# Rescheduling across engines: ternary-weight preparation and layer-norm statistics in the prepare phase, rotary and softmax steps in the attention phase

A Trainium2 kernel in raw Bass, reviewed for correctness before it was run.

## The reference

~~~python
import numpy as np
import jax
import jax.numpy as jnp
def _softmax(x, axis=-1):
    return jax.nn.softmax(x, axis=axis)
def _gelu(x):
    return jax.nn.gelu(x, approximate=True)
def _silu(x):
    return jax.nn.silu(x)
def _sigmoid(x):
    return jax.nn.sigmoid(x)
def _layernorm(x, axis=-1, eps=1e-05):
    m = jnp.mean(x, axis=axis, keepdims=True)
    v = jnp.var(x, axis=axis, keepdims=True)
    return (x - m) / jnp.sqrt(v + eps)
def _scatter_add(tgt, idx, src, axis=0):
    return tgt.at[idx].add(src)
def _segment_sum(src, seg, n):
    return jax.ops.segment_sum(src, seg, n)
kernel_name = 'mk_prb_d1_jaxref_r4_5a2ba7'
def setup_inputs(seed: int=0):
    np.random.seed(seed)
    _w = jnp.asarray
    def _L0_attn_setup():
        import jax, jax.numpy as jnp
        import numpy as np
        DIM = 512
        N_HEADS = 16
        KV_RANK = 128
        NOPE = 128
        ROPE = 64
        VDIM = 128
        QK_HEAD = NOPE + ROPE
        THETA = 10000.0
        EPS = 1e-06
        SCALE = QK_HEAD ** (-0.5)
        NEG_INF = -1e+30
        def precompute_freqs(seq_len, head_dim, theta=THETA):
            freqs = 1.0 / theta ** (np.arange(0, head_dim, 2, dtype=np.float32) / head_dim)
            ang = np.outer(np.arange(seq_len, dtype=np.float32), freqs)
            return (jnp.asarray(np.cos(ang)), jnp.asarray(np.sin(ang)))
        def apply_rope(x, cos, sin):
            x2 = x.reshape(*x.shape[:-1], -1, 2)
            x0, x1 = (x2[..., 0], x2[..., 1])
            c = cos[None, :, None, :]
            s = sin[None, :, None, :]
            r0 = x0 * c - x1 * s
            r1 = x0 * s + x1 * c
            return jnp.stack([r0, r1], axis=-1).reshape(x.shape)
        def rmsnorm(x, w, eps=EPS):
            rms = jnp.sqrt(jnp.mean(x * x, axis=-1, keepdims=True) + eps)
            return x / rms * w
        key = jax.random.key(seed)
        ks = jax.random.split(key, 5)
        B, S = (2, 512)
        sc = lambda n: 1.0 / np.sqrt(n)
        return {'x': jax.random.normal(ks[0], (B, S, DIM), jnp.float32), 'wq': jax.random.normal(ks[1], (N_HEADS * QK_HEAD, DIM), jnp.float32) * sc(DIM), 'wkv_a': jax.random.normal(ks[2], (KV_RANK + ROPE, DIM), jnp.float32) * sc(DIM), 'wkv_b': jax.random.normal(ks[3], (N_HEADS * (NOPE + VDIM), KV_RANK), jnp.float32) * sc(KV_RANK), 'wo': jax.random.normal(ks[4], (DIM, N_HEADS * VDIM), jnp.float32) * sc(N_HEADS * VDIM), 'kv_norm_w': jnp.ones((KV_RANK,), jnp.float32)}
    _L0_attn_in = _L0_attn_setup()
    def _L0_ffn_setup():
        import jax, jax.numpy as jnp
        import numpy as np
        B, S, D_IN, D_OUT = (4, 512, 512, 512)
        EPS = 1e-10
        key = jax.random.key(seed)
        kx, kw, kb = jax.random.split(key, 3)
        x = jax.random.normal(kx, (B, S, D_IN), dtype=jnp.float32)
        weight = jax.random.normal(kw, (D_OUT, D_IN), dtype=jnp.float32) * 0.02
        bias = jax.random.normal(kb, (D_OUT,), dtype=jnp.float32) * 0.02
        return {'x': x, 'weight': weight, 'bias': bias}
    _L0_ffn_in = _L0_ffn_setup()
    _d = {'L0_attn_x': _L0_attn_in['x'], 'L0_attn_wq': _L0_attn_in['wq'], 'L0_attn_wkv_a': _L0_attn_in['wkv_a'], 'L0_attn_wkv_b': _L0_attn_in['wkv_b'], 'L0_attn_wo': _L0_attn_in['wo'], 'L0_attn_kv_norm_w': _L0_attn_in['kv_norm_w'], 'L0_ffn_weight': _L0_ffn_in['weight'], 'L0_ffn_bias': _L0_ffn_in['bias']}
    _x0 = _d['L0_attn_x']
    _d['L0_attn_x'] = jax.random.normal(jax.random.fold_in(jax.random.key(seed), 1), (1, 2048, 512), dtype=_x0.dtype)
    del _x0
    return _d
def reference(L0_attn_x, L0_attn_wq, L0_attn_wkv_a, L0_attn_wkv_b, L0_attn_wo, L0_attn_kv_norm_w, L0_ffn_weight, L0_ffn_bias):
    def _L0_attn_ref(x, wq, wkv_a, wkv_b, wo, kv_norm_w):
        import jax, jax.numpy as jnp
        import numpy as np
        DIM = 512
        N_HEADS = 16
        KV_RANK = 128
        NOPE = 128
        ROPE = 64
        VDIM = 128
        QK_HEAD = NOPE + ROPE
        THETA = 10000.0
        EPS = 1e-06
        SCALE = QK_HEAD ** (-0.5)
        NEG_INF = -1e+30
        def precompute_freqs(seq_len, head_dim, theta=THETA):
            freqs = 1.0 / theta ** (np.arange(0, head_dim, 2, dtype=np.float32) / head_dim)
            ang = np.outer(np.arange(seq_len, dtype=np.float32), freqs)
            return (jnp.asarray(np.cos(ang)), jnp.asarray(np.sin(ang)))
        def apply_rope(x, cos, sin):
            x2 = x.reshape(*x.shape[:-1], -1, 2)
            x0, x1 = (x2[..., 0], x2[..., 1])
            c = cos[None, :, None, :]
            s = sin[None, :, None, :]
            r0 = x0 * c - x1 * s
            r1 = x0 * s + x1 * c
            return jnp.stack([r0, r1], axis=-1).reshape(x.shape)
        def rmsnorm(x, w, eps=EPS):
            rms = jnp.sqrt(jnp.mean(x * x, axis=-1, keepdims=True) + eps)
            return x / rms * w
        B, S, _ = x.shape
        cos, sin = precompute_freqs(S, ROPE)
        q = (x @ wq.T).reshape(B, S, N_HEADS, QK_HEAD)
        q_nope, q_pe = (q[..., :NOPE], q[..., NOPE:])
        q_pe = apply_rope(q_pe, cos, sin)
        kv = x @ wkv_a.T
        kv_lat, k_pe = (kv[..., :KV_RANK], kv[..., KV_RANK:])
        k_pe = apply_rope(k_pe[:, :, None, :], cos, sin)[:, :, 0, :]
        wkv_b_h = wkv_b.reshape(N_HEADS, NOPE + VDIM, KV_RANK)
        q_lat = jnp.einsum('bshd,hdc->bshc', q_nope, wkv_b_h[:, :NOPE])
        kv_cache = rmsnorm(kv_lat, kv_norm_w)
        scores = (jnp.einsum('bshc,btc->bsht', q_lat, kv_cache) + jnp.einsum('bshr,btr->bsht', q_pe, k_pe)) * SCALE
        causal = jnp.tril(jnp.ones((S, S), bool))
        scores = jnp.where(causal[None, :, None, :], scores, NEG_INF)
        attn = jax.nn.softmax(scores, axis=-1)
        out_lat = jnp.einsum('bsht,btc->bshc', attn, kv_cache)
        out = jnp.einsum('bshc,hdc->bshd', out_lat, wkv_b_h[:, NOPE:])
        return out.reshape(B, S, N_HEADS * VDIM) @ wo.T
    def _L0_ffn_ref(x, weight, bias):
        import jax, jax.numpy as jnp
        import numpy as np
        B, S, D_IN, D_OUT = (4, 512, 512, 512)
        EPS = 1e-10
        scale = jnp.mean(jnp.abs(weight))
        w_t = jnp.clip(jnp.round(weight / (scale + EPS)), -1.0, 1.0)
        w_ste = weight + jax.lax.stop_gradient(w_t * scale - weight)
        return jnp.einsum('bsi,oi->bso', x, w_ste) + bias
    x = L0_attn_x
    xn = _layernorm(x, axis=-1)
    x = x + _L0_attn_ref(xn, L0_attn_wq, L0_attn_wkv_a, L0_attn_wkv_b, L0_attn_wo, L0_attn_kv_norm_w) + _L0_ffn_ref(xn, L0_ffn_weight, L0_ffn_bias)
    return x
_drawn_inputs = setup_inputs
def setup_inputs(seed=0):
    import zlib
    import numpy as np
    out = dict(_drawn_inputs(seed))
    spreads = {'L0_attn_kv_norm_w': (1.0, 0.2)}
    factors = {'L0_ffn_bias': 3.017}
    for name, (base, spread) in spreads.items():
        noise = np.random.default_rng([zlib.crc32(name.encode()), seed]).standard_normal(out[name].shape)
        drawn = base * np.exp(spread * noise) if base else spread * noise
        out[name] = jnp.asarray(drawn.astype(out[name].dtype))
    for name, factor in factors.items():
        out[name] = (out[name] * factor).astype(out[name].dtype)
    return out
~~~

## The kernel before

This version passed the check below.

Parts that the change does not touch are left out, as marked.

~~~python
from contextlib import ExitStack
import numpy as np
import concourse.bass as bass
from concourse import mybir
ALU = mybir.AluOpType
ACT = mybir.ActivationFunctionType
AXX = mybir.AxisListType.X
F32 = mybir.dt.float32
F32R = mybir.dt.float32r
BF16 = mybir.dt.bfloat16
ENG = mybir.EngineType
P = 128
S = 2048
D = 512
H = 16
NOPE = 128
ROPE = 64
HALF = ROPE // 2
RANK = 128
VDIM = 128
QK = NOPE + ROPE
IT = D // P
CW = 512
NCH = S // CW
QB = CW // P
NT = S // P
SCALE = float(QK) ** -0.5
MASKED = -1.0e30
LN_EPS = 1e-5
RMS_EPS = 1e-6
FFN_EPS = 1e-10
LINEAR_SLOTS = {5: (0,), 6: (1,), 7: (2, 3)}
LOWEST = -3.0e38
PT_RING = 3
def need(eng, sem, value):
    if isinstance(value, int) and value <= 0:
        return
    eng.wait_ge(sem, value)
def heads_before(pos):
    j, m, p = pos
    return H * j + 2 * m + p
def tiles_before(pos):
    j, m, p = pos
    return QB * H * (j * (j + 1) // 2) + QB * (j + 1) * (2 * m + p)
def rows_before(pos):
    return QB * heads_before(pos)
def pairs_before(pos):
    j, m, p = pos
    return (H // 2) * j + m
def tiles_of(pos):
    return QB * (pos[0] + 1)
def first_of_chunk(pos):
    return isinstance(pos[1], int) and pos[1:] == (0, 0)
def first_row(pos, k):
    return max(0, k - QB * pos[0])
def rotary_unit(nxt, units):
    if nxt[2]:
        return None
    return units * 3 // 4 if first_of_chunk(nxt) else units // 2
def walk(nc, engine, step):
    def two_steps(j, m):
        step((j, m, 1), (j, m, 0), (j, m + 1, 0))
        step((j, m + 1, 0), (j, m, 1), (j, m + 1, 1))
    for j in range(NCH):
        step((j, 0, 0), (j - 1, H // 2 - 1, 1) if j else None, (j, 0, 1))
        if j == 0:
            two_steps(0, 0)
        with nc.Fori(0 if j else 1, H // 2 - 1, engines=[engine]) as m:
            two_steps(j, m)
        step((j, H // 2 - 1, 1), (j, H // 2 - 1, 0), (j + 1, 0, 0) if j + 1 < NCH else None)
    step(None, (NCH - 1, H // 2 - 1, 1), None)
def build_prepare(nc, t, keep, stored):
    with ExitStack() as ctx:
        def sb(name, shape, dt=F32):
            return ctx.enter_context(nc.sbuf_tensor(name, shape, dt))
        def ps(name, shape):
            return ctx.enter_context(nc.psum_tensor(name, shape, F32))
        def sem(name):
            return ctx.enter_context(nc.semaphore(name))
# ... lines 80 to 205 left out
        def _(sp):
            def load_head(c, k):
# ... lines 208 to 211 left out
                sp.dma_start(wo[i][:, :, :], wo_heads[h]).then_inc(s_load[i], 16)
            sp.dma_start(x_in[:, :, :], x_chunks[NCH - 1]).then_inc(s_x, 16)
            sp.dma_start(ident[:, :], t["ident"]).then_inc(s_const, 16)
            sp.dma_start(w_kva[:, :, :], t["wkv_a"].rearrange("(a p) i -> p a i", p=96)).then_inc(s_const, 16)
# ... lines 216 to 218 left out
            sp.dma_start(sinN[:, :], t["sinN"].rearrange("p n c -> p (n c)")).then_inc(s_tables, 16)
            sp.dma_start(keep["cosT"][:, :], t["cosT"][0]).then_inc(s_tables, 16)
            sp.dma_start(keep["sinT"][:, :], t["sinT"][0]).then_inc(s_tables, 16)
            def round_(c, first, more):
                d = c * -1 + (NCH - 1)
                for k in range(QB):
# ... lines 225 to 230 left out
                    if k == 0 and more:
                        sp.wait_ge(s_xhat, QB * (c + 1))
                        sp.wait_ge(s_xb, QB * (c + 1))
                        sp.dma_start(x_in[:, :, :], x_chunks[d - 1]).then_inc(s_x, 16)
                    if k == 1 and more:
                        sp.wait_ge(s_xT_l, QB * (c + 1))
# ... lines 237 to 251 left out
        def _(pool):
            def low_parts(c, k):
# ... lines 254 to 256 left out
                pool.tensor_tensor(wkb_l[i][:, :, :], wkb[i][:, :, :], wkb_h[i][:, :, :].bitcast(F32),
                                   ALU.subtract).then_inc(s_low, 1)
                pool.wait_ge(s_high, 3 * n + 2)
                pool.wait_ge(s_low, 3 * n + 1)
                pool.tensor_tensor(wqp_l[half, :], wqp[half, :], wqp_h[half, :].bitcast(F32),
                                   ALU.subtract).then_inc(s_low, 1)
                pool.wait_ge(s_high, 3 * n + 3)
                pool.wait_ge(s_low, 3 * n + 2)
                pool.tensor_tensor(wqn_l[i][:, :], wqn[i][:, :], wqn_h[i][:, :].bitcast(F32),
                                   ALU.subtract).then_inc(s_low, 1)
            def norm(c):
                need(pool, s_var, c + 1)
                pool.tensor_tensor(rstd[:, :], var_eps[:, :], minus_half[:, :], ALU.pow).then_inc(s_rstd, 1)
            def add_bias(c):
                need(pool, s_acc, QB * c)
                pool.wait_ge(s_x, 16 * (c + 1))
                for b in range(QB):
                    pool.tensor_tensor(xb[:, b, :], x_in[:, b, :], bias_all[:, :], ALU.add).then_inc(s_xb, 1)
            def rotary_key(c, b):
                n = QB * c + b
# ... lines 277 to 280 left out
                need(pool, s_kpe_h, QB * c)
                pool.tensor_tensor(roped[:, b, 0:HALF], by_cos[:, b, 0:HALF], by_sin[:, b, HALF:], ALU.subtract)
                pool.tensor_tensor(roped[:, b, HALF:], by_cos[:, b, HALF:], by_sin[:, b, 0:HALF],
                                   ALU.add).then_inc(s_roped, 1)
            def low_keys(c, b):
                n = QB * c + b
                pool.wait_ge(s_kpe_h, n + 1)
                pool.tensor_tensor(kpe[:, b, 1, :], roped[:, b, :], kpe[:, b, 0, :].bitcast(F32),
                                   ALU.subtract).then_inc(s_kpe_l, 1)
                pool.wait_ge(s_vh, n + 1)
                pool.tensor_tensor(at(keep["V_l"], c, b, RANK), lat[:, b, :], at(keep["V_h"], c, b, RANK).bitcast(F32),
                                   ALU.subtract)
            pool.memset(minus_half[:, :], -0.5).then_inc(s_ones, 1)
            pool.wait_ge(s_ones, 2)
            low_parts(0, 0)
            norm(0)
            def round_(c, first, more):
                for s in range(4 * QB):
                    if s in (4, 5, 7, 9):
                        rotary_key(c, (4, 5, 7, 9).index(s))
                    if s == 5 and first:
                        pool.wait_ge(s_bcast_out, 2)
                        pool.wait_ge(s_tern, 4)
                        add_bias(0)
                    if s in (6, 8, 10, 11):
                        low_keys(c, (6, 8, 10, 11).index(s))
                    if s == 11 and more:
                        norm(c + 1)
                    if s == 12 and more:
                        add_bias(c + 1)
                    if s % 4 == 2 and (more or s < 12):
                        low_parts(c, s // 4 + 1)
            rounds(ENG.Pool, round_)
        @block.scalar
        def _(act):
# ... lines 316 to 343 left out
            def x_high(c, b):
                if b == 0:
                    need(act, s_xT_out, 16 * c)
                act.wait_ge(s_xT, QB * c + b + 1)
                act.activation(xT[:, 0, :, b * P:(b + 1) * P], pX[b % 2][:, :, :], ACT.Copy).then_inc(s_xT_h, 1)
            def square(c, b):
# ... lines 350 to 352 left out
                act.activation(squares[:, :], pKV[b % 2][:, 0:RANK], ACT.Square,
                               accum_out=sumsq[:, b:b + 1]).then_inc(s_sumsq, 1)
            def high_keys(c, b):
                n = QB * c + b
# ... lines 357 to 361 left out
            def high_keys_transposed(c, b):
                act.wait_ge(s_kT, QB * c + b + 1)
                keys = pF[1 - b % 2]
                act.activation(at(keep["Kn_h"], c, b, P), keys[:, 0:P], ACT.Copy)
                act.activation(at(keep["Kp"], c, b, P), keys[:, P:2 * P], ACT.Copy).then_inc(s_kT_h, 1)
# ... lines 367 to 369 left out
            act.dma_start(keep["mask_f32"][:, :], t["mask"]).then_inc(s_const, 16)
            act.dma_start(w_ffn[:, :, :], t["w_ffn"].rearrange("(a p) i -> p a i", p=P)).then_inc(s_w, 16)
            act.wait_ge(s_const, 16 * 6)
            act.activation(keep["mask"][:, :], keep["mask_f32"][:, :], ACT.Copy)
            act.activation(keep["ident16"][:, :], ident[:, :], ACT.Copy)
            act.activation(order[:, :], keep["order_f32"][:, :], ACT.Copy).then_inc(s_order, 1)
            act.wait_ge(s_aT, 1)
            act.activation(kvaT_h[:, :, 0:96], pX[0][:, :, 0:96], ACT.Copy).then_inc(s_aT_h, 1)
            act.wait_ge(s_aT, 2)
            act.activation(kvaT_h[:, :, 96:128], pX[1][:, :, 0:32], ACT.Copy).then_inc(s_aT_h, 1)
            for x in range(2):
                act.activation(kvaT_h[:, :, 128 + HALF * x:128 + HALF * (x + 1)], pX[1][:, :, 32 + x:96:2],
                               ACT.Copy).then_inc(s_aT_h, 1)
            high_parts(0, 0)
            def high_linear(it):
                act.wait_ge(s_wT, it + 1)
                act.activation(ffnT_h[:, it, :], pF[it % 2][:, :], ACT.Copy).then_inc(s_wT_h, 1)
            def round_(c, first, more):
                for s in range(4 * QB):
                    if s < 4:
                        x_high(c, s)
                    if s in (4, 5, 7, 9):
                        square(c, (4, 5, 7, 9).index(s))
                    if first and s in LINEAR_SLOTS:
                        for it in LINEAR_SLOTS[s]:
                            high_linear(it)
                    if s in (6, 8, 10, 11):
                        high_keys(c, (6, 8, 10, 11).index(s))
                    if s >= 12:
                        high_keys_transposed(c, s - 12)
                    weights(c, s // 4, s % 4)
                    if s % 4 == 1 and (more or s < 12):
                        high_parts(c, s // 4 + 1)
            rounds(ENG.Activation, round_)
        @block.vector
        def _(dve):
            def normalise(c):
                dve.wait_ge(s_x, 16 * (c + 1))
                for b in range(QB):
                    dve.bn_stats(stats[:, b, :], x_in[:, b, :]).then_inc(s_stats, 4)
                dve.wait_ge(s_ones, 2)
                dve.wait_ge(s_stats, 16 * (c + 1))
                for b in range(QB):
                    dve.bn_aggr(moments[:, b, :], stats[:, b, :]).then_inc(s_moments, 1)
                dve.wait_ge(s_moments, QB * (c + 1))
                dve.tensor_scalar(var_eps[:, :], moments[:, :, 1], LN_EPS, None, ALU.add).then_inc(s_var, 1)
            def scale_x(c):
                dve.wait_ge(s_rstd, c + 1)
                need(dve, s_xT, QB * c)
                for b in range(QB):
                    dve.tensor_scalar(xhat[:, b, :], x_in[:, b, :], moments[:, b, 0:1], rstd[:, b:b + 1],
                                      ALU.subtract, ALU.mult).then_inc(s_xhat, 1)
            def x_low(c, b):
                cols = slice(b * P, (b + 1) * P)
                dve.wait_ge(s_xT_h, QB * c + b + 1)
                dve.tensor_tensor(xT[:, 1, :, cols], pX[b % 2][:, :, :], xT[:, 0, :, cols].bitcast(F32),
                                  ALU.subtract).then_inc(s_xT_l, 1)
            def linear(c, b):
                dve.wait_ge(s_ffn, QB * c + b + 1)
                dve.wait_ge(s_xb, QB * c + b + 1)
                if b == 0:
                    need(dve, s_acc_out, 16 * c)
                dve.tensor_tensor(residual[:, b, :], pF[b % 2][:, :], xb[:, b, :], ALU.add).then_inc(s_acc, 1)
            def rotary_key(c, b):
                n = QB * c + b
                rotary = pKV[b % 2][:, RANK:RANK + ROPE]
                dve.wait_ge(s_sumsq, n + 1)
                need(dve, s_roped, QB * c)
                dve.tensor_tensor(by_cos[:, b, :], rotary, at(cosN, c, b, ROPE), ALU.mult)
                dve.tensor_tensor(by_sin[:, b, :], rotary, at(sinN, c, b, ROPE), ALU.mult).then_inc(s_rot, 1)
                need(dve, s_rrms, QB * c)
                dve.tensor_scalar(ms[:, b:b + 1], sumsq[:, b:b + 1], 1.0 / RANK, RMS_EPS,
                                  ALU.mult, ALU.add).then_inc(s_ms, 1)
            def latent_row(c, b):
                dve.wait_ge(s_rrms, QB * c + b + 1)
                need(dve, s_kT, QB * c)
                dve.scalar_tensor_tensor(out=lat[:, b, :], in0=pKV[b % 2][:, 0:RANK], scalar=rrms[:, b:b + 1],
                                         in1=norm_all[:, :], op0=ALU.mult, op1=ALU.mult).then_inc(s_lat, 1)
            def low_keys_transposed(c, b):
                dve.wait_ge(s_kT_h, QB * c + b + 1)
                dve.tensor_tensor(at(keep["Kn_l"], c, b, P), pF[1 - b % 2][:, 0:P], at(keep["Kn_h"], c, b, P).bitcast(F32),
                                  ALU.subtract).then_inc(s_kT_l, 1)
            def weights(c, k, part):
                n, i = QB * c + k, k % 2
                if part == 0:
                    dve.wait_ge(s_woT_h, n + 1)
                    dve.tensor_tensor(woT_l[:, :], pW[0][:, :], woT_h[:, :].bitcast(F32),
                                      ALU.subtract).then_inc(s_woT_l, 1)
                elif part == 1:
                    dve.wait_ge(s_pe_h, n + 1)
                    dve.tensor_copy(Wp[:, 1, :, ROPE * (1 - i):ROPE * (2 - i)], pP[:, 1, :, :]).then_inc(s_pe_l, 1)
                elif part == 2:
                    dve.wait_ge(s_q_h, n + 1)
                    dve.tensor_tensor(Wq[1 - i][:, 1, :, :], pQ, Wq[1 - i][:, 0, :, :].bitcast(F32),
                                      ALU.subtract).then_inc(s_q_l, 1)
                else:
                    dve.wait_ge(s_v_h, n + 1)
                    dve.tensor_tensor(Wv[1 - i][:, 1, :], pW[1][:, :], Wv[1 - i][:, 0, :].bitcast(F32),
                                      ALU.subtract).then_inc(s_v_l, 1)
            dve.memset(ones[:, :], 1.0).then_inc(s_ones, 1)
            dve.wait_ge(s_bcast, 2)
            dve.tensor_copy(bias_all[:, :], pKV[0][:, :]).then_inc(s_bcast_out, 1)
            dve.tensor_copy(norm_all[:, :], pKV[1][:, 0:RANK]).then_inc(s_bcast_out, 1)
            normalise(0)
            dve.wait_ge(s_aT_h, 4)
            dve.tensor_tensor(kvaT_l[:, :, 0:96], pX[0][:, :, 0:96], kvaT_h[:, :, 0:96].bitcast(F32), ALU.subtract)
            dve.tensor_tensor(kvaT_l[:, :, 96:128], pX[1][:, :, 0:32], kvaT_h[:, :, 96:128].bitcast(F32),
                              ALU.subtract)
            for x in range(2):
                cols = slice(128 + HALF * x, 128 + HALF * (x + 1))
                kva_low = dve.tensor_tensor(kvaT_l[:, :, cols], pX[1][:, :, 32 + x:96:2],
                                            kvaT_h[:, :, cols].bitcast(F32), ALU.subtract)
            kva_low.then_inc(s_aT_l, 1)
            scale_x(0)
            def quantise(s):
                if s == 0:
                    dve.wait_ge(s_w, 16)
                    dve.tensor_reduce(wsum[:, 0:1], w_flat, AXX, ALU.add, apply_absolute_value=True).then_inc(s_abs, 1)
                elif s == 1:
                    dve.wait_ge(s_total, 1)
                    dve.tensor_scalar(wsum[:, 1:2], pF[1][:, 0:1], 1.0 / (D * D), None, ALU.mult).then_inc(s_thr, 1)
                    dve.wait_ge(s_thr, 1)
                    dve.tensor_scalar(wsum[:, 2:3], wsum[:, 1:2], FFN_EPS, 0.5, ALU.add, ALU.mult).then_inc(s_thr, 1)
                    dve.tensor_scalar(wsum[:, 4:5], wsum[:, 1:2], FFN_EPS, -0.5, ALU.add, ALU.mult).then_inc(s_thr, 1)
                    dve.wait_ge(s_thr, 3)
                    dve.tensor_scalar(w_pos, w_flat, wsum[:, 2:3], None, ALU.is_gt).then_inc(s_tern, 1)
                elif s == 2:
                    dve.tensor_scalar(w_neg, w_flat, wsum[:, 4:5], None, ALU.is_lt).then_inc(s_tern, 1)
                    dve.wait_ge(s_tern, 2)
                    dve.tensor_tensor(w_neg, w_pos, w_neg, ALU.subtract).then_inc(s_tern, 1)
                elif s == 3:
                    dve.wait_ge(s_tern, 3)
                    dve.scalar_tensor_tensor(out=w_pos, in0=w_neg, scalar=wsum[:, 1:2], in1=w_flat,
                                             op0=ALU.mult, op1=ALU.subtract).then_inc(s_tern, 1)
                elif s == 4:
                    dve.wait_ge(s_tern, 4)
                    dve.tensor_tensor(w_pos, w_pos, w_flat, ALU.add).then_inc(s_tern, 1)
            def low_linear(it):
                dve.wait_ge(s_wT_h, it + 1)
                dve.tensor_tensor(ffnT_l[:, it, :], pF[it % 2][:, :], ffnT_h[:, it, :].bitcast(F32),
                                  ALU.subtract).then_inc(s_wT_l, 1)
            def round_(c, first, more):
                for s in range(4 * QB):
                    if s < 4:
                        x_low(c, s)
                    if s == 4 and first:
                        dve.wait_ge(s_tables, 64)
                    if s in (5, 7, 9):
                        latent_row(c, (5, 7, 9).index(s))
                    if s in (4, 5, 7, 9):
                        rotary_key(c, (4, 5, 7, 9).index(s))
                    if first and s in LINEAR_SLOTS:
                        for it in LINEAR_SLOTS[s]:
                            low_linear(it)
                    if s in (8, 9, 10, 11):
                        linear(c, s - 8)
                    if s == 10:
                        latent_row(c, 3)
                    if s == 11 and more:
                        normalise(c + 1)
                    if s >= 12:
                        low_keys_transposed(c, s - 12)
                    weights(c, s // 4, s % 4)
                    if first:
                        quantise(s)
                    if s == 12 and more:
                        scale_x(c + 1)
            rounds(ENG.DVE, round_)
        @block.tensor
        def _(pe):
            def transpose_x(c, b):
                n = QB * c + b
                pe.wait_ge(s_xhat, n + 1)
                if b >= 2:
                    pe.wait_ge(s_xT_l, n - 1)
                for it in range(IT):
                    mm = pe.transpose(pX[b % 2][:, it, :], xhat[:, b, it * P:(it + 1) * P], ident[:, :])
                mm.then_inc(s_xT, 1)
            def product(out, b, w_h, w_l, done):
                cols = slice(b * P, (b + 1) * P)
# ... lines 550 to 577 left out
            def weights(c, k, part):
# ... lines 579 to 585 left out
                elif part == 1:
# ... lines 587 to 593 left out
                    mm.then_inc(s_pe, 1)
                elif part == 2:
                    pe.wait_ge(s_low, 3 * n + 3)
                    pe.wait_ge(s_woT_l, n + 1)
# ... lines 598 to 601 left out
                    mm.then_inc(s_q, 1)
                else:
                    pe.wait_ge(s_pe_l, n + 1)
                    for x, (a, b) in enumerate(((wkb_h, woT_h), (wkb_h, woT_l), (wkb_l, woT_h))):
                        mm = pe.matmul(pW[1][:, :], a[i][:, 1, :], b[:, :], start=(x == 0), stop=(x == 2))
                    mm.then_inc(s_v, 1)
            pe.wait_ge(s_ones, 2)
            pe.wait_ge(s_const, 16 * 6)
            pe.matmul(pKV[0][:, :], ones[0:1, :], rows[:, 0:D], start=True, stop=True).then_inc(s_bcast, 1)
            pe.matmul(pKV[1][:, 0:RANK], ones[0:1, :], rows[:, D:], start=True, stop=True).then_inc(s_bcast, 1)
            for a in range(2):
                for it in range(IT):
                    mm = pe.transpose(pX[a][:, it, 0:96], w_kva[:, a, it * P:(it + 1) * P], ident[0:96, 0:96])
                mm.then_inc(s_aT, 1)
            pe.wait_ge(s_aT_l, 1)
            pe.wait_ge(s_bcast_out, 2)
            pe.wait_ge(s_order, 1)
            def transpose_linear(it):
                if it == 0:
                    pe.wait_ge(s_tern, 5)
                need(pe, s_wT_l, it - 1)
                for a in range(IT):
                    mm = pe.transpose(pF[it % 2][:, a * P:(a + 1) * P], w_ste[:, a, it * P:(it + 1) * P],
                                      ident[:, :])
                mm.then_inc(s_wT, 1)
            def round_(c, first, more):
                for s in range(4 * QB):
                    if s < 4:
                        transpose_x(c, s)
                    if s in (4, 5, 7, 9):
                        latent(c, (4, 5, 7, 9).index(s))
                    if first and s == 1:
                        pe.wait_ge(s_abs, 1)
                        pe.matmul(pF[1][:, 0:1], ones[:, :], wsum[:, 0:1], start=True, stop=True).then_inc(s_total, 1)
                    if first and s in LINEAR_SLOTS:
                        for it in LINEAR_SLOTS[s]:
                            transpose_linear(it)
                    if first and s == 8:
                        pe.wait_ge(s_wT_l, IT)
                    if s in (8, 9, 10, 11):
                        linear(c, s - 8)
                    if s >= 12:
                        transpose_keys(c, s - 12)
                    weights(c, s // 4, s % 4)
            rounds(ENG.PE, round_)
def build_attention(nc, t, keep, stored):
    with ExitStack() as ctx:
        def sb(name, shape, dt=F32):
            return ctx.enter_context(nc.sbuf_tensor(name, shape, dt))
        def ps(name, shape=(P, 512)):
            return ctx.enter_context(nc.psum_tensor(name, list(shape), F32))
        def sem(name):
            return ctx.enter_context(nc.semaphore(name))
        xT, Wq, Wp, Wv = (keep[k] for k in ("xT", "Wq", "Wp", "Wv"))
        cosT = [keep["cosT"], sb("cosT1", [P, CW])]
        sinT = [keep["sinT"], sb("sinT1", [P, CW])]
        acc = [keep["acc0"], sb("acc1", [P, QB, D])]
# ... lines 659 to 713 left out
        def _(sp):
            def load_rotary(pos):
                sp.wait_ge(rot_projected, pairs_before(pos))
                sp.dma_start(Wp[:, :, :, :].bitcast(F32), t["wp_scr"][pos[1]]).then_inc(wp_in, 16)
            def load_q(pos):
# ... lines 719 to 723 left out
            def load_chunk(j):
                sp.wait_ge(lat_projected, H * j)
                sp.wait_ge(rot_projected, H // 2 * j)
                sp.dma_start(xT[:, :, :, :].bitcast(F32), t["xT_scr"][j]).then_inc(xT_in, 16)
            def load_tables(j):
                need(sp, rot_read, H // 2 * (j - 1))
                need(sp, result_out, 16 * (j - 1))
                sp.dma_start(cosT[j % 2][:, :], t["cosT"][j]).then_inc(tables_in, 16)
                sp.dma_start(sinT[j % 2][:, :], t["sinT"][j]).then_inc(tables_in, 16)
                sp.dma_start(acc[j % 2][:, :, :], t["acc_scr"][j]).then_inc(tables_in, 16)
            def store_chunk(j):
                sp.wait_ge(accumulated, QB * H * (j + 1))
# ... lines 736 to 767 left out
        def _(pe):
            def project_rotary(pos):
# ... lines 770 to 773 left out
                for it in range(IT):
                    mm = product(p_rot[:, :], Wp, it)
                mm.then_inc(rot_projected, 1)
            def project_latent(pos, it):
                g, p = heads_before(pos), pos[2]
# ... lines 779 to 827 left out
            def project_out(pos, i):
# ... lines 829 to 835 left out
                mm.then_inc(out_projected, 1)
            def step(cur, prev, nxt):
                units = tiles_of(cur) if cur else tiles_of(prev)
                tiles = tiles_of(prev) if prev else 0
# ... lines 840 to 864 left out
        def _(dve):
            def copy_scores(pos, u):
                j, p = pos[0], pos[2]
                i, b = u // (j + 1), u % (j + 1)
                width = P * (i + 1) if b == j else CW
                n = tiles_before(pos) + u
                dve.wait_ge(scored, n + 1)
                dve.tensor_scalar(probs[p][:, i, b * CW:b * CW + width], p_score[u % 2][:, 0:width], SCALE, LOWEST,
                                  ALU.mult, ALU.max, accum_out=part_max[p][:, i, b:b + 1]).then_inc(copied, 1)
                if b == j:
                    dve.wait_ge(copied, n + 1)
                    need(dve, exped, rows_before(pos) - QB)
                    dve.tensor_reduce(neg_max[p][:, i:i + 1], part_max[p][:, i, 0:j + 1], AXX, ALU.max,
                                      negate=True).then_inc(maxed, 1)
            def split_tile(pos, k):
                r, cols = k % PT_RING, slice(first_row(pos, k) * P, CW)
                dve.wait_ge(pT_high, tiles_before(pos) + k + 1)
                dve.tensor_tensor(pT_l[r][:, cols], p_tr[r][:, cols], pT_h[r][:, cols].bitcast(F32),
                                  ALU.subtract).then_inc(pT_split, 1)
            def rotate(pos):
                if first_of_chunk(pos):
                    need(dve, tables_in, 48 * pos[0])
                dve.wait_ge(rot_projected, pairs_before(pos) + 1)
                need(dve, rot_added, pairs_before(pos))
                dve.tensor_tensor(rot_cos[:, :], p_rot[:, :], cosT[pos[0] % 2][:, :], ALU.mult)
                for q in range(P // HALF):
                    to, of = slice(HALF * q, HALF * (q + 1)), slice(HALF * (q ^ 1), HALF * ((q ^ 1) + 1))
                    last = dve.tensor_tensor(rot_sin[to, :], p_rot[of, :], sinT[pos[0] % 2][of, :], ALU.mult)
                last.then_inc(rot_read, 1)
            def split_query(pos):
                p = pos[2]
                dve.wait_ge(q_high, heads_before(pos) + 1)
                dve.tensor_tensor(q_l[p][:, :], p_lat[:, :], q_h[p][:, :].bitcast(F32), ALU.subtract).then_inc(q_split, 1)
            def split_output(pos):
                dve.wait_ge(o_high, heads_before(pos) + 1)
                dve.tensor_tensor(o_l[:, :], p_out[:, :], o_h[:, :].bitcast(F32), ALU.subtract).then_inc(o_split, 1)
            def accumulate(pos):
                g, p = heads_before(pos), pos[2]
# ... lines 903 to 907 left out
                for i in range(QB):
                    dve.wait_ge(out_projected, QB * g + i + 1)
                    dve.scalar_tensor_tensor(out=a[:, i, :], in0=p_result[i][:, :],
                                             scalar=inv_sum[p][:, i:i + 1], in1=a[:, i, :],
                                             op0=ALU.mult, op1=ALU.add).then_inc(accumulated, 1)
            def step(cur, prev, nxt):
                units = tiles_of(cur) if cur else tiles_of(prev)
                tiles = tiles_of(prev) if prev else 0
                for u in range(units):
                    if cur:
                        copy_scores(cur, u)
                    if u < tiles:
                        split_tile(prev, u)
                    if nxt and u == rotary_unit(nxt, units):
                        rotate(nxt)
                if prev:
                    split_output(prev)
                if nxt:
                    split_query(nxt)
                if prev:
                    accumulate(prev)
            rotate((0, 0, 0))
            split_query((0, 0, 0))
            walk(nc, ENG.DVE, step)
        @block.scalar
        def _(act):
            def exp_row(pos, i):
                p, width = pos[2], P * (QB * pos[0] + i + 1)
                act.wait_ge(maxed, rows_before(pos) + i + 1)
                need(act, inverted, heads_before(pos) - 1)
                act.activation(probs[p][:, i, 0:width], probs[p][:, i, 0:width], ACT.Exp,
                               bias=neg_max[p][:, i:i + 1], scale=1.0,
                               accum_out=row_sum[p][:, i:i + 1]).then_inc(exped, 1)
            def high_tile(pos, k):
                r, cols, n = k % PT_RING, slice(first_row(pos, k) * P, CW), tiles_before(pos)
                act.wait_ge(transposed, n + k + 1)
                need(act, pv_done, n + k - PT_RING + 1 if k >= PT_RING else n)
                act.activation(pT_h[r][:, cols], p_tr[r][:, cols], ACT.Copy).then_inc(pT_high, 1)
            def high_output(pos):
# ... lines 947 to 950 left out
            def high_query(pos):
                act.wait_ge(lat_projected, heads_before(pos) + 1)
                free_query(pos)
                act.activation(q_h[pos[2]][:, :], p_lat[:, :], ACT.Copy).then_inc(q_high, 1)
            def high_rotary(pos):
                p = pos[2]
                act.wait_ge(rot_added, pairs_before(pos) + 1)
                free_query(pos)
                for half in (slice(0, ROPE), slice(ROPE, P)):
                    last = act.activation(qp_h[p][half, :], rotated[ROPE * p:ROPE * (p + 1), :], ACT.Copy)
                last.then_inc(qp_high, 1)
            def free_query(pos):
                j, m, p = pos
                if first_of_chunk(pos):
                    need(act, scored, tiles_before((j - 1, H // 2 - 1, 1)) if j else 0)
                else:
                    need(act, scored, tiles_before((j, m, 0)) if p else tiles_before((j, m - 1, 1)))
            def step(cur, prev, nxt):
                units = tiles_of(cur) if cur else tiles_of(prev)
                tiles = tiles_of(prev) if prev else 0
                for u in range(units):
                    if u < tiles:
                        high_tile(prev, u)
                    if cur and (u + 1) % (cur[0] + 1) == 0:
                        exp_row(cur, u // (cur[0] + 1))
                    if cur and cur[2] == 0 and u == 1:
                        high_rotary(nxt)
                if prev:
                    high_output(prev)
                if nxt and nxt[2] == 0:
                    high_rotary(nxt)
                if nxt:
                    high_query(nxt)
            high_rotary((0, 0, 0))
            high_query((0, 0, 0))
            walk(nc, ENG.Activation, step)
        @block.gpsimd
        def _(pool):
            def add_rotary(pos):
                pool.wait_ge(rot_read, pairs_before(pos) + 1)
                need(pool, qp_ready, 2 * heads_before(pos))
                pool.tensor_tensor(rotated[:, :], rot_cos[:, :], rot_sin[:, :], ALU.add).then_inc(rot_added, 1)
            def low_rotary(pos):
                p = pos[2]
                own = slice(ROPE * p, ROPE * (p + 1))
                pool.wait_ge(qp_high, heads_before(pos) + 1)
                if p:
                    pool.wait_ge(qp_ready, 2 * heads_before(pos))
                else:
                    pool.wait_ge(rot_added, pairs_before(pos) + 1)
                pool.tensor_tensor(qp_l[p][0:ROPE, :], rotated[own, :], qp_h[p][own, :].bitcast(F32),
                                   ALU.subtract).then_inc(qp_ready, 1)
                pool.wait_ge(qp_ready, 2 * heads_before(pos) + 1)
                pool.tensor_tensor(qp_l[p][ROPE:P, :], rotated[own, :], qp_h[p][own, :].bitcast(F32),
                                   ALU.subtract).then_inc(qp_ready, 1)
            def step(cur, prev, nxt):
                if nxt and nxt[2] == 0:
                    add_rotary(nxt)
# ... lines 1009 to 1013 left out
def build(nc, t):
    with ExitStack() as ctx:
        def sb(name, shape, dt=F32):
            return ctx.enter_context(nc.sbuf_tensor(name, shape, dt))
# ... lines 1018 to 1036 left out
        stored = {k: ctx.enter_context(nc.semaphore(f"{k}_stored")) for k in ("xT", "acc", "wp")}
        for k in ("wq", "wv"):
            stored[k] = [ctx.enter_context(nc.semaphore(f"{k}_stored{i}")) for i in range(2)]
# ... lines 1040 to 1060 left out
_INS = {"x": "L0_attn_x", "wq": "L0_attn_wq", "wkv_a": "L0_attn_wkv_a", "wkv_b": "L0_attn_wkv_b",
        "wo": "L0_attn_wo", "kv_norm_w": "L0_attn_kv_norm_w", "w_ffn": "L0_ffn_weight", "b_ffn": "L0_ffn_bias"}
def kernel(**inputs):
# ... lines 1064 to 1070 left out
    for name, a in arrays.items():
        t[name] = nc.dram_tensor(f"in_{name}", a.shape, F32, kind="ExternalInput").ap()
        feeds[f"in_{name}"] = a
    t["out"] = nc.dram_tensor("out_0", (S, D), F32, kind="ExternalOutput").ap()
    for name, shape, dt in (("xT_scr", (NCH, P, 2, IT, CW), F32), ("acc_scr", (NCH, P, QB, D), F32),
                            ("wq_scr", (H, P, 2, IT, P), F32), ("wp_scr", (H // 2, P, 2, IT, P), F32), ("wv_scr", (H, P, 2, D), F32)):
        t[name] = nc.dram_tensor(name, shape, dt, kind="Internal").ap()
# ... lines 1078 to 1081 left out
~~~

## The change

The change shortens the critical path without changing the mathematics. The sum of absolute FFN weights moves from VectorE to an `Abs` activation with an accumulator. Ternary quantisation takes four slots instead of five, so the weight transposes can start at slot 4. Layer-norm statistics, the scaling of x and the rotary products are cut into single instructions and spread over slots, and ScalarE takes the last softmax row after the work that other engines wait for.

~~~diff
--- before.py
+++ after.py
@@ -28,9 +28,9 @@
 MASKED = -1.0e30
 LN_EPS = 1e-5
 RMS_EPS = 1e-6
 FFN_EPS = 1e-10
-LINEAR_SLOTS = {5: (0,), 6: (1,), 7: (2, 3)}
+LINEAR_SLOTS = {4: (0,), 5: (1,), 6: (2,), 7: (3,)}
 LOWEST = -3.0e38
 PT_RING = 3
 def need(eng, sem, value):
     if isinstance(value, int) and value <= 0:
@@ -55,9 +55,9 @@
     return max(0, k - QB * pos[0])
 def rotary_unit(nxt, units):
     if nxt[2]:
         return None
-    return units * 3 // 4 if first_of_chunk(nxt) else units // 2
+    return units * 3 // 4 if first_of_chunk(nxt) else units // 2 - 1
 def walk(nc, engine, step):
     def two_steps(j, m):
         step((j, m, 1), (j, m, 0), (j, m + 1, 0))
         step((j, m + 1, 0), (j, m, 1), (j, m + 1, 1))
@@ -295,14 +295,14 @@
             low_parts(0, 0)
             norm(0)
             def round_(c, first, more):
                 for s in range(4 * QB):
+                    if s == 4 and first:
+                        pool.wait_ge(s_bcast_out, 2)
+                        pool.wait_ge(s_tern, 3)
+                        add_bias(0)
                     if s in (4, 5, 7, 9):
                         rotary_key(c, (4, 5, 7, 9).index(s))
-                    if s == 5 and first:
-                        pool.wait_ge(s_bcast_out, 2)
-                        pool.wait_ge(s_tern, 4)
-                        add_bias(0)
                     if s in (6, 8, 10, 11):
                         low_keys(c, (6, 8, 10, 11).index(s))
                     if s == 11 and more:
                         norm(c + 1)
@@ -380,8 +380,10 @@
             for x in range(2):
                 act.activation(kvaT_h[:, :, 128 + HALF * x:128 + HALF * (x + 1)], pX[1][:, :, 32 + x:96:2],
                                ACT.Copy).then_inc(s_aT_h, 1)
             high_parts(0, 0)
+            act.wait_ge(s_w, 16)
+            act.activation(w_pos, w_flat, ACT.Abs, accum_out=wsum[:, 0:1]).then_inc(s_abs, 1)
             def high_linear(it):
                 act.wait_ge(s_wT, it + 1)
                 act.activation(ffnT_h[:, it, :], pF[it % 2][:, :], ACT.Copy).then_inc(s_wT_h, 1)
             def round_(c, first, more):
@@ -402,24 +404,25 @@
                         high_parts(c, s // 4 + 1)
             rounds(ENG.Activation, round_)
         @block.vector
         def _(dve):
-            def normalise(c):
-                dve.wait_ge(s_x, 16 * (c + 1))
-                for b in range(QB):
-                    dve.bn_stats(stats[:, b, :], x_in[:, b, :]).then_inc(s_stats, 4)
+            def block_stats(c, b):
+                if b == 0:
+                    dve.wait_ge(s_x, 16 * (c + 1))
+                dve.bn_stats(stats[:, b, :], x_in[:, b, :]).then_inc(s_stats, 4)
+            def moments_of_x(c):
                 dve.wait_ge(s_ones, 2)
                 dve.wait_ge(s_stats, 16 * (c + 1))
                 for b in range(QB):
                     dve.bn_aggr(moments[:, b, :], stats[:, b, :]).then_inc(s_moments, 1)
                 dve.wait_ge(s_moments, QB * (c + 1))
                 dve.tensor_scalar(var_eps[:, :], moments[:, :, 1], LN_EPS, None, ALU.add).then_inc(s_var, 1)
-            def scale_x(c):
-                dve.wait_ge(s_rstd, c + 1)
-                need(dve, s_xT, QB * c)
-                for b in range(QB):
-                    dve.tensor_scalar(xhat[:, b, :], x_in[:, b, :], moments[:, b, 0:1], rstd[:, b:b + 1],
-                                      ALU.subtract, ALU.mult).then_inc(s_xhat, 1)
+            def scale_x(c, b):
+                if b == 0:
+                    dve.wait_ge(s_rstd, c + 1)
+                    need(dve, s_xT, QB * c)
+                dve.tensor_scalar(xhat[:, b, :], x_in[:, b, :], moments[:, b, 0:1], rstd[:, b:b + 1],
+                                  ALU.subtract, ALU.mult).then_inc(s_xhat, 1)
             def x_low(c, b):
                 cols = slice(b * P, (b + 1) * P)
                 dve.wait_ge(s_xT_h, QB * c + b + 1)
                 dve.tensor_tensor(xT[:, 1, :, cols], pX[b % 2][:, :, :], xT[:, 0, :, cols].bitcast(F32),
@@ -469,9 +472,11 @@
             dve.memset(ones[:, :], 1.0).then_inc(s_ones, 1)
             dve.wait_ge(s_bcast, 2)
             dve.tensor_copy(bias_all[:, :], pKV[0][:, :]).then_inc(s_bcast_out, 1)
             dve.tensor_copy(norm_all[:, :], pKV[1][:, 0:RANK]).then_inc(s_bcast_out, 1)
-            normalise(0)
+            for b in range(QB):
+                block_stats(0, b)
+            moments_of_x(0)
             dve.wait_ge(s_aT_h, 4)
             dve.tensor_tensor(kvaT_l[:, :, 0:96], pX[0][:, :, 0:96], kvaT_h[:, :, 0:96].bitcast(F32), ALU.subtract)
             dve.tensor_tensor(kvaT_l[:, :, 96:128], pX[1][:, :, 0:32], kvaT_h[:, :, 96:128].bitcast(F32),
                               ALU.subtract)
@@ -479,31 +484,30 @@
                 cols = slice(128 + HALF * x, 128 + HALF * (x + 1))
                 kva_low = dve.tensor_tensor(kvaT_l[:, :, cols], pX[1][:, :, 32 + x:96:2],
                                             kvaT_h[:, :, cols].bitcast(F32), ALU.subtract)
             kva_low.then_inc(s_aT_l, 1)
-            scale_x(0)
+            for b in range(QB):
+                scale_x(0, b)
             def quantise(s):
                 if s == 0:
-                    dve.wait_ge(s_w, 16)
-                    dve.tensor_reduce(wsum[:, 0:1], w_flat, AXX, ALU.add, apply_absolute_value=True).then_inc(s_abs, 1)
-                elif s == 1:
                     dve.wait_ge(s_total, 1)
                     dve.tensor_scalar(wsum[:, 1:2], pF[1][:, 0:1], 1.0 / (D * D), None, ALU.mult).then_inc(s_thr, 1)
-                    dve.wait_ge(s_thr, 1)
+                    dve.tensor_scalar(wsum[:, 3:4], pF[1][:, 0:1], -1.0 / (D * D), None, ALU.mult).then_inc(s_thr, 1)
+                    dve.wait_ge(s_thr, 2)
                     dve.tensor_scalar(wsum[:, 2:3], wsum[:, 1:2], FFN_EPS, 0.5, ALU.add, ALU.mult).then_inc(s_thr, 1)
                     dve.tensor_scalar(wsum[:, 4:5], wsum[:, 1:2], FFN_EPS, -0.5, ALU.add, ALU.mult).then_inc(s_thr, 1)
-                    dve.wait_ge(s_thr, 3)
+                    dve.wait_ge(s_thr, 4)
                     dve.tensor_scalar(w_pos, w_flat, wsum[:, 2:3], None, ALU.is_gt).then_inc(s_tern, 1)
+                elif s == 1:
+                    dve.wait_ge(s_tern, 1)
+                    dve.scalar_tensor_tensor(out=w_neg, in0=w_flat, scalar=wsum[:, 4:5], in1=w_pos,
+                                             op0=ALU.is_lt, op1=ALU.subtract).then_inc(s_tern, 1)
                 elif s == 2:
-                    dve.tensor_scalar(w_neg, w_flat, wsum[:, 4:5], None, ALU.is_lt).then_inc(s_tern, 1)
                     dve.wait_ge(s_tern, 2)
-                    dve.tensor_tensor(w_neg, w_pos, w_neg, ALU.subtract).then_inc(s_tern, 1)
+                    dve.scalar_tensor_tensor(out=w_pos, in0=w_neg, scalar=wsum[:, 3:4], in1=w_flat,
+                                             op0=ALU.mult, op1=ALU.subtract).then_inc(s_tern, 1)
                 elif s == 3:
                     dve.wait_ge(s_tern, 3)
-                    dve.scalar_tensor_tensor(out=w_pos, in0=w_neg, scalar=wsum[:, 1:2], in1=w_flat,
-                                             op0=ALU.mult, op1=ALU.subtract).then_inc(s_tern, 1)
-                elif s == 4:
-                    dve.wait_ge(s_tern, 4)
                     dve.tensor_tensor(w_pos, w_pos, w_flat, ALU.add).then_inc(s_tern, 1)
             def low_linear(it):
                 dve.wait_ge(s_wT_h, it + 1)
                 dve.tensor_tensor(ffnT_l[:, it, :], pF[it % 2][:, :], ffnT_h[:, it, :].bitcast(F32),
@@ -524,17 +528,19 @@
                     if s in (8, 9, 10, 11):
                         linear(c, s - 8)
                     if s == 10:
                         latent_row(c, 3)
-                    if s == 11 and more:
-                        normalise(c + 1)
+                    if more and s in (6, 7, 8, 9):
+                        block_stats(c + 1, s - 6)
+                    if more and s == 10:
+                        moments_of_x(c + 1)
                     if s >= 12:
                         low_keys_transposed(c, s - 12)
                     weights(c, s // 4, s % 4)
                     if first:
                         quantise(s)
-                    if s == 12 and more:
-                        scale_x(c + 1)
+                    if more and s >= 12:
+                        scale_x(c + 1, s - 12)
             rounds(ENG.DVE, round_)
         @block.tensor
         def _(pe):
             def transpose_x(c, b):
@@ -612,14 +618,16 @@
             for a in range(2):
                 for it in range(IT):
                     mm = pe.transpose(pX[a][:, it, 0:96], w_kva[:, a, it * P:(it + 1) * P], ident[0:96, 0:96])
                 mm.then_inc(s_aT, 1)
+            pe.wait_ge(s_abs, 1)
+            pe.matmul(pF[1][:, 0:1], ones[:, :], wsum[:, 0:1], start=True, stop=True).then_inc(s_total, 1)
             pe.wait_ge(s_aT_l, 1)
             pe.wait_ge(s_bcast_out, 2)
             pe.wait_ge(s_order, 1)
             def transpose_linear(it):
                 if it == 0:
-                    pe.wait_ge(s_tern, 5)
+                    pe.wait_ge(s_tern, 4)
                 need(pe, s_wT_l, it - 1)
                 for a in range(IT):
                     mm = pe.transpose(pF[it % 2][:, a * P:(a + 1) * P], w_ste[:, a, it * P:(it + 1) * P],
                                       ident[:, :])
@@ -629,11 +637,8 @@
                     if s < 4:
                         transpose_x(c, s)
                     if s in (4, 5, 7, 9):
                         latent(c, (4, 5, 7, 9).index(s))
-                    if first and s == 1:
-                        pe.wait_ge(s_abs, 1)
-                        pe.matmul(pF[1][:, 0:1], ones[:, :], wsum[:, 0:1], start=True, stop=True).then_inc(s_total, 1)
                     if first and s in LINEAR_SLOTS:
                         for it in LINEAR_SLOTS[s]:
                             transpose_linear(it)
                     if first and s == 8:
@@ -880,18 +885,21 @@
                 r, cols = k % PT_RING, slice(first_row(pos, k) * P, CW)
                 dve.wait_ge(pT_high, tiles_before(pos) + k + 1)
                 dve.tensor_tensor(pT_l[r][:, cols], p_tr[r][:, cols], pT_h[r][:, cols].bitcast(F32),
                                   ALU.subtract).then_inc(pT_split, 1)
-            def rotate(pos):
-                if first_of_chunk(pos):
-                    need(dve, tables_in, 48 * pos[0])
-                dve.wait_ge(rot_projected, pairs_before(pos) + 1)
-                need(dve, rot_added, pairs_before(pos))
-                dve.tensor_tensor(rot_cos[:, :], p_rot[:, :], cosT[pos[0] % 2][:, :], ALU.mult)
-                for q in range(P // HALF):
+            def rotate(pos, op):
+                if op == 0:
+                    if first_of_chunk(pos):
+                        need(dve, tables_in, 48 * pos[0])
+                    dve.wait_ge(rot_projected, pairs_before(pos) + 1)
+                    need(dve, rot_added, pairs_before(pos))
+                    dve.tensor_tensor(rot_cos[:, :], p_rot[:, :], cosT[pos[0] % 2][:, :], ALU.mult)
+                else:
+                    q = op - 1
                     to, of = slice(HALF * q, HALF * (q + 1)), slice(HALF * (q ^ 1), HALF * ((q ^ 1) + 1))
                     last = dve.tensor_tensor(rot_sin[to, :], p_rot[of, :], sinT[pos[0] % 2][of, :], ALU.mult)
-                last.then_inc(rot_read, 1)
+                    if op == 4:
+                        last.then_inc(rot_read, 1)
             def split_query(pos):
                 p = pos[2]
                 dve.wait_ge(q_high, heads_before(pos) + 1)
                 dve.tensor_tensor(q_l[p][:, :], p_lat[:, :], q_h[p][:, :].bitcast(F32), ALU.subtract).then_inc(q_split, 1)
@@ -917,17 +925,19 @@
                     if cur:
                         copy_scores(cur, u)
                     if u < tiles:
                         split_tile(prev, u)
-                    if nxt and u == rotary_unit(nxt, units):
-                        rotate(nxt)
+                    for op in range(5):
+                        if nxt and nxt[2] == 0 and u == min(rotary_unit(nxt, units) + op // 2, units - 1):
+                            rotate(nxt, op)
                 if prev:
                     split_output(prev)
                 if nxt:
                     split_query(nxt)
                 if prev:
                     accumulate(prev)
-            rotate((0, 0, 0))
+            for op in range(5):
+                rotate((0, 0, 0), op)
             split_query((0, 0, 0))
             walk(nc, ENG.DVE, step)
         @block.scalar
         def _(act):
@@ -970,16 +980,18 @@
                 tiles = tiles_of(prev) if prev else 0
                 for u in range(units):
                     if u < tiles:
                         high_tile(prev, u)
-                    if cur and (u + 1) % (cur[0] + 1) == 0:
+                    if cur and (u + 1) % (cur[0] + 1) == 0 and u + 1 < units:
                         exp_row(cur, u // (cur[0] + 1))
                     if cur and cur[2] == 0 and u == 1:
                         high_rotary(nxt)
+                if nxt and nxt[2] == 0:
+                    high_rotary(nxt)
                 if prev:
                     high_output(prev)
-                if nxt and nxt[2] == 0:
-                    high_rotary(nxt)
+                if cur:
+                    exp_row(cur, QB - 1)
                 if nxt:
                     high_query(nxt)
             high_rotary((0, 0, 0))
             high_query((0, 0, 0))
~~~

## The check

The check is the build for the chip, then a run in the instruction-level simulator with its race detector on. The run must end, and the outputs must be finite and agree with the reference within bounds. The ways it can end:

A. it passes
B. a data race: two accesses to the same memory (SBUF, PSUM or DRAM) that nothing orders, a PSUM bank conflict among them
C. a semaphore race: a wait that different increments can meet, or an increment or clear that is not ordered with a wait and can change what the wait sees
D. deadlock or hang: instructions wait on each other for ever, whether the build finds the cycle, the simulator stops, or the run times out
E. NaN or inf turns up in an output or on the way
F. wrong values: finite, but they differ from the reference by more than the check allows
G. a read of memory that was never written or still holds another tile's data, or an access out of bounds
H. the build refuses the kernel: no space, an operand or instruction that the hardware rules do not allow, or a check of the builder such as low-precision accumulation
I. the chip stops the program with an error

## The review, before the run

**Weight sum, `wsum`, `w_pos`.** ScalarE waits for `s_w` 16, writes `w_pos` and `wsum[:, 0:1]`, and increments `s_abs`. PE waits for `s_abs` 1, multiplies into `pF[1][:, 0:1]` and increments `s_total`. VectorE waits for `s_total` before reading `pF[1]` or overwriting `w_pos`. This chain also orders VectorE's reads of `w_flat` behind the DMA, although its own `s_w` wait is gone. The new PE wait closes no visible cycle: ScalarE's visible PE waits before it are `s_aT` 1 and 2, which PE has already signalled. `high_parts(0, 0)` is hidden, but it handles the first head.

**Quantisation counts.** `s_thr` reaches 2 after the two PSUM reads and 4 after the thresholds, and both values are waited for. `s_tern` counts 1 (`is_gt`), 2 (`w_neg`), 3 (`w_pos` product) and 4 (final add), each waited for before its dependent. Column 3 of `wsum` exists because column 4 was already in use.

**Quantisation signs.** For w above the threshold, `w_neg` = 0 − 1 and times −scale gives +scale. Below it, 1 × −scale. In between, 0. The result matches the old one.

**`xb` against the quantisation scratch.** The old `s_tern` 4 wait suggests that `xb` shares memory with `w_neg`. The last read of `w_neg` now carries `s_tern` 3, and Pool waits for 3.

**`pF` reuse.** `transpose_linear(0)` waits for `s_tern` 4, so VectorE has finished with `pF[1]` before `transpose_linear(1)` writes it. Transposes 2 and 3 wait for `s_wT_l` 1 and 2, which suits two banks. Slot 8 still waits for `s_wT_l` 4.

**Early `block_stats`.** VectorE now blocks at slot 6 on `s_x` 16(c+2).
- SP issues that load after `s_xhat` and `s_xb` reach 4(c+1).
- In round 0, `s_xb` comes from Pool slot 4, which needs `s_tern` 3 from VectorE slot 2.
- In later rounds it comes from Pool slot 12 of the previous round, and `s_xhat` from VectorE slots 12 to 15 of that round.
- Nothing visible leads back to slot 6 or later.

Four increments of 4 give the 16 per chunk that `moments_of_x` expects. `norm(c + 1)` at Pool slot 11 follows `s_var` from slot 10. `scale_x` checks `s_rstd` and `s_xT` at b = 0, before its first write. PE waits per block on `s_xhat`.

**Rotary split.** `units // 2 - 1` gives 1, 3, 5, 7 for j = 0..3. The five operations fall at +0, +0, +1, +1, +2, clamped to `units - 1`, so each runs once per pair. At j = 0 a chunk change puts all five at unit 3. `rot_read` rises only at op 4, after all `p_rot` and table reads. All five precede `split_output(prev)`, so a bank shared with `project_out`'s results would still be ordered if PE waits for `o_split` there.

**ScalarE order.**
- `high_rotary(nxt)` needs VectorE's rotation, which precedes `split_output`, so it cannot wait on `high_output`.
- `high_output(prev)` needs the PV products of `prev`, which use earlier exponentials.
- `exp_row(cur, QB - 1)` needs `maxed` from VectorE's unit loop. It still precedes `high_query(nxt)`, and `exped` keeps its row order.
- Rows 0 to 2 stay in the loop through `u + 1 < units`, and the final `cur = None` step is guarded.

**Numerics.** The accumulator may sum in another order, changing the mean by about 1e-7 relative. A threshold flip among 262,144 weights is improbable.

**Least trusted place.** PE's hidden unit loop shares `rotary_unit`. At j = 0 `project_rotary` moves from unit 2 to unit 1. If `p_rot` shared a bank with a result and relied on the score ring for ordering, the earlier position would race. The sibling helpers state their waits explicitly, and VectorE moves with PE, so this looks unlikely. Next is an SP wait in hidden lines ahead of the x load; those should concern slots 0 to 3 or the previous round.

Chances: A 86%, B 5%, C 1%, D 4%, E 0.5%, F 2%, G 0.5%, H 0.5%, I 0.5%.

Forecast: A.

## The result

The version passed the check.

## An earlier try

An earlier version of this change deadlocked:

~~~text
DeadlockException: Deadlock detected!
simulate(): machine quiescent with 34 timeline(s) still parked — deadlock:
  core 0 I-1227: parked on SemWait { wait: SyncWait { sync_type: semaphore, id: 123, ant_name: Some("s_x"), wait_mode: sem_ge_imm, wait_value: Some(32), wait_reg: None }, receive_overhead_ns: 11 }
  core 0 I-1757: parked on DeviceAcquire { device: Engine { engine: PE, component: WAIT_STAGE }, role: OTHER, parts: DeviceParts { mask: 65535, mode: 0 } }
  core 0 I-1757: parked on SemWait { wait: SyncWait { sync_type: semaphore, id: 155, ant_name: Some("s_woT_l"), wait_mode: sem_ge_imm, wait_value: Some(2), wait_reg: None }, receive_overhead_ns: 29 }
  core 0 I-1758: parked on DeviceAcquire { device: Engine { engine: PE, component: WAIT_STAGE }, role: OTHER, parts: DeviceParts { mask: 65535, mode: 0 } }
  core 0 I-1759: parked on DeviceAcquire { device: Engine { engine: PE, component: WAIT_STAGE }, role: OTHER, parts: DeviceParts { mask: 65535, mode: 0 } }
  core 0 I-1760: parked on DeviceAcquire { device: Engine { engine: PE, component: WAIT_STAGE }, role: OTHER, parts: DeviceParts { mask: 65535, mode: 0 } }
[cut]
~~~

From that version to this one:

~~~diff
--- before.py
+++ after.py
@@ -290,24 +290,24 @@
                 pool.wait_ge(s_vh, n + 1)
                 pool.tensor_tensor(at(keep["V_l"], c, b, RANK), lat[:, b, :], at(keep["V_h"], c, b, RANK).bitcast(F32),
                                    ALU.subtract)
             pool.memset(minus_half[:, :], -0.5).then_inc(s_ones, 1)
             pool.wait_ge(s_ones, 2)
             low_parts(0, 0)
             norm(0)
             def round_(c, first, more):
                 for s in range(4 * QB):
-                    if s in (4, 5, 7, 9):
-                        rotary_key(c, (4, 5, 7, 9).index(s))
-                    if s == 5 and first:
+                    if s == 4 and first:
                         pool.wait_ge(s_bcast_out, 2)
                         pool.wait_ge(s_tern, 3)
                         add_bias(0)
+                    if s in (4, 5, 7, 9):
+                        rotary_key(c, (4, 5, 7, 9).index(s))
                     if s in (6, 8, 10, 11):
                         low_keys(c, (6, 8, 10, 11).index(s))
                     if s == 11 and more:
                         norm(c + 1)
                     if s == 12 and more:
                         add_bias(c + 1)
                     if s % 4 == 2 and (more or s < 12):
                         low_parts(c, s // 4 + 1)
             rounds(ENG.Pool, round_)
@@ -523,21 +523,21 @@
                     if s in (4, 5, 7, 9):
                         rotary_key(c, (4, 5, 7, 9).index(s))
                     if first and s in LINEAR_SLOTS:
                         for it in LINEAR_SLOTS[s]:
                             low_linear(it)
                     if s in (8, 9, 10, 11):
                         linear(c, s - 8)
                     if s == 10:
                         latent_row(c, 3)
-                    if more and s in (4, 5, 6, 7):
-                        block_stats(c + 1, s - 4)
-                    if more and s == 8:
+                    if more and s in (6, 7, 8, 9):
+                        block_stats(c + 1, s - 6)
+                    if more and s == 10:
                         moments_of_x(c + 1)
                     if s >= 12:
                         low_keys_transposed(c, s - 12)
                     weights(c, s // 4, s % 4)
                     if first:
                         quantise(s)
                     if more and s >= 12:
                         scale_x(c + 1, s - 12)
             rounds(ENG.DVE, round_)
~~~

## Why

**Early statistics.** This is very probably the place that failed in the earlier try, and the tool text can be counted out.

- In that version `block_stats(c + 1, s - 4)` put VectorE's wait for `s_x` 32 in slot 4 of the first round. A waiter on `s_x` 32 is printed.
- PE is parked on `s_woT_l` 2. The wait is `n + 1`, so n = 1, which is k = 1, part 2, slot 6.
- VectorE's second `s_woT_l` increment belongs to `weights(0, 1, 0)`, also in slot 4 but after `block_stats`. VectorE had therefore passed slot 0 and not finished slot 4.

The likely ring, in code order:

1. VectorE in slot 4 waits for the second x load.
2. SP issues that load only after `sp.wait_ge(s_xb, QB * (c + 1))`.
3. Pool raises `s_xb` in `add_bias(0)`, which stood in slot 5 behind `rotary_key(0, 1)`.
4. Pool's `rotary_key(0, 1)` reads `by_cos` and `by_sin`, which VectorE writes in its own slot 5, after the blocked slot 4.

The waits at the head of Pool's `rotary_key` are left out and Pool's parked instruction is cut, so step 4 is inferred from the data.

The present version changes both ends. Pool's `add_bias(0)` now stands ahead of `rotary_key` in slot 4 and needs `s_tern` 3, which VectorE raises in slot 2. VectorE's wait now stands in slot 6, after `rotary_key(0, 1)`. By the visible code either move alone breaks this ring; neither was run alone.

In later rounds the load for chunk c + 1 needs `s_xb` and `s_xhat` at 4(c + 1). Both come from slots 12 to 15 of the round before.

**Reuse behind that load.** SP overwrites `x_in` only after `s_xhat` and `s_xb`, so after all of its visible readers. VectorE's wait on the new `s_x` value therefore also implies that `scale_x(c)` has finished with `moments`. `scale_x` waits at b = 0 for `s_xT` 4c before any write to `xhat`; PE waits block by block on `s_xhat`.

**Quantisation.** `s_thr` reaches 2 before the thresholds and 4 before the comparison. `s_tern` counts 1 to 4. All consumers were renumbered together: PE from 5 to 4, Pool from 4 to 3. A PE wait left at 5 would never be met. A Pool wait left at 4 would only have been later. The negated mean in `wsum[:, 3:4]` compensates for `w_neg` being `is_lt` minus `w_pos`; keeping `wsum[:, 1:2]` there would have flipped the sign of every non-zero ternary weight.

**`pF[1]`.** PE writes the total, VectorE reads it twice, and `transpose_linear(0)` waits for `s_tern` 4 before slot 5 reuses the bank. PE, ScalarE and VectorE all read `LINEAR_SLOTS`, so they move together.

**Rotary split.** `nxt[2] == 0` is tested before `rotary_unit(nxt, units) + op // 2`. Without it, `None` plus an integer would stop the build. The `min` clamp keeps all five operations inside the unit loop, and only op 4 raises `rot_read`.

**Last softmax row.** `u + 1 < units` removes exactly the last row from the loop and `exp_row(cur, QB - 1)` restores it. Dropping the guard would exponentiate that row twice and overrun `exped`.

**Not settled.** PE's unit loop and parts of SP are left out. What `s_tern` protects in `add_bias(0)` is not shown, nor is any gain in speed.

## On a chip

The pass leaves open the time saved and the last bits of the `Abs` accumulator sum, which sets the ternary threshold; nothing shown measures either on a chip. The Trainium skill page "VectorE: DVE Perf Modes" says that a fresh per-partition scalar can be read stale by the next VectorE instruction without a semaphore; by the code, the `s_thr` and `s_tern` waits cover the new chain.

## The review in hindsight

The forecast was right. The deciding step was to follow the early `block_stats` wait through SP to its producers: "In round 0, `s_xb` comes from Pool slot 4, which needs `s_tern` 3 from VectorE slot 2." That is the path the earlier try very probably closed into a ring, and the review checked that no visible wait leads back to slot 6 or later.

Two gaps remain, though neither made a step wrong. The step names only `s_tern` 3, yet Pool must also get past everything in its program before slot 4, such as `low_parts(0, 1)` in slot 2, which needs `s_high`, presumably raised by ScalarE's `high_parts`, whose body is left out. Pool's program order was very probably the link that mattered in the earlier try. The review also gave its least trust to PE's hidden unit loop and only second place to the SP load, although the shifted wait on `s_x` is where the earlier try very probably stuck.

## What to carry to other kernels

When a wait moves earlier in a slotted schedule, follow its semaphore through every engine back to a producer, and at each engine list what stands ahead of that producer in program order. If any of it needs something that stands after the wait in the waiting engine's program, in a later slot or the same one, the schedule deadlocks, as the earlier try very probably did on `s_x` 32. Count the first round by itself: its producers can stand in other slots than those of the later rounds. In a deadlock dump, turn each parked wait value back into slot and part to find how far the stuck engine got.
